# Clean-up of a raw multi-engine mixed-decay kernel: named chunk and group counts in the semaphore thresholds, merged tile-statistics helper, tidied prologue branch, reordered end of the Vector batch

A Trainium2 kernel in raw Bass, reviewed for correctness before it was run.

## The reference

~~~python
import numpy as np
import jax
import jax.numpy as jnp
def _softmax(x, axis=-1):
    return jax.nn.softmax(x, axis=axis)
def _gelu(x):
    return jax.nn.gelu(x, approximate=True)
def _silu(x):
    return jax.nn.silu(x)
def _sigmoid(x):
    return jax.nn.sigmoid(x)
def _layernorm(x, axis=-1, eps=1e-05):
    m = jnp.mean(x, axis=axis, keepdims=True)
    v = jnp.var(x, axis=axis, keepdims=True)
    return (x - m) / jnp.sqrt(v + eps)
def _scatter_add(tgt, idx, src, axis=0):
    return tgt.at[idx].add(src)
def _segment_sum(src, seg, n):
    return jax.ops.segment_sum(src, seg, n)
kernel_name = 'mk_prb_d1_jaxref_r2_836a6c'
def setup_inputs(seed: int=0):
    np.random.seed(seed)
    _w = jnp.asarray
    def _L0_attn_setup():
        import jax, jax.numpy as jnp
        import numpy as np
        N_EMBD = 512
        N_ATTN = 512
        N_HEAD = 16
        N_LAYER = 12
        LAYER_ID = 5
        CTX = 1024
        BATCH = 8
        HEAD_SIZE = N_ATTN // N_HEAD
        K_CLAMP = 60.0
        K_EPS = 1e-16
        def _time_decay_init():
            first = 1
            f1 = 3.0 + (LAYER_ID - first) / (N_LAYER - 1 - first) * (1.2 - 3.0)
            f2 = 0.65 + (LAYER_ID - first) / (N_LAYER - 1 - first) * (0.4 - 0.65)
            if LAYER_ID == first:
                f1 += 0.5
            if LAYER_ID == N_LAYER - 2:
                f2 = 0.4
            if LAYER_ID == N_LAYER - 1:
                f2 = 0.37
            h = np.arange(N_HEAD, dtype=np.float64)
            decay_speed = np.power(f2, h / (N_HEAD - 1) * 7) * f1
            return np.log(decay_speed).astype(np.float32)[:, None]
        key = jax.random.key(seed)
        ks = jax.random.split(key, 5)
        x = jax.random.normal(ks[0], (BATCH, CTX, N_EMBD), dtype=jnp.float32)
        tm = np.ones((1, 1, N_EMBD), dtype=np.float32)
        tm[0, 0, :N_EMBD // 2] = 0.0
        scale = 0.02
        return {'x': x, 'time_decay': jnp.asarray(_time_decay_init()), 'time_first': jnp.full((N_HEAD, 1), np.log(0.3), dtype=jnp.float32), 'time_mix': jnp.asarray(tm), 'Wk': jax.random.normal(ks[1], (N_ATTN, N_EMBD), dtype=jnp.float32) * scale, 'Wv': jax.random.normal(ks[2], (N_ATTN, N_EMBD), dtype=jnp.float32) * scale, 'Wr': jax.random.normal(ks[3], (N_ATTN, N_EMBD), dtype=jnp.float32) * scale, 'Wo': jax.random.normal(ks[4], (N_EMBD, N_ATTN), dtype=jnp.float32) * scale}
    _L0_attn_in = _L0_attn_setup()
    def _L0_ffn_setup():
        import jax, jax.numpy as jnp
        import numpy as np
        LN_EPS = 0.001
        EPS = 1e-05
        QB = 128.0
        def ste_round(x):
            return x + jax.lax.stop_gradient(jnp.round(x) - x)
        key = jax.random.key(seed)
        k1, k2 = jax.random.split(key)
        x = jax.random.normal(k1, (4, 4096, 512), dtype=jnp.float32)
        weight = jax.random.normal(k2, (512, 512), dtype=jnp.float32) * 0.02
        ln_gamma = jnp.ones((512,), dtype=jnp.float32)
        ln_beta = jnp.zeros((512,), dtype=jnp.float32)
        return {'x': x, 'weight': weight, 'ln_gamma': ln_gamma, 'ln_beta': ln_beta}
    _L0_ffn_in = _L0_ffn_setup()
    _d = {'L0_attn_x': _L0_attn_in['x'], 'L0_attn_time_decay': _L0_attn_in['time_decay'], 'L0_attn_time_first': _L0_attn_in['time_first'], 'L0_attn_time_mix': _L0_attn_in['time_mix'], 'L0_attn_Wk': _L0_attn_in['Wk'], 'L0_attn_Wv': _L0_attn_in['Wv'], 'L0_attn_Wr': _L0_attn_in['Wr'], 'L0_attn_Wo': _L0_attn_in['Wo'], 'L0_ffn_weight': _L0_ffn_in['weight'], 'L0_ffn_ln_gamma': _L0_ffn_in['ln_gamma'], 'L0_ffn_ln_beta': _L0_ffn_in['ln_beta']}
    _x0 = _d['L0_attn_x']
    _d['L0_attn_x'] = jax.random.normal(jax.random.fold_in(jax.random.key(seed), 1), (8, 1024, 512), dtype=_x0.dtype)
    del _x0
    return _d
def reference(L0_attn_x, L0_attn_time_decay, L0_attn_time_first, L0_attn_time_mix, L0_attn_Wk, L0_attn_Wv, L0_attn_Wr, L0_attn_Wo, L0_ffn_weight, L0_ffn_ln_gamma, L0_ffn_ln_beta):
    def _L0_attn_ref(x, time_decay, time_first, time_mix, Wk, Wv, Wr, Wo):
        import jax, jax.numpy as jnp
        import numpy as np
        N_EMBD = 512
        N_ATTN = 512
        N_HEAD = 16
        N_LAYER = 12
        LAYER_ID = 5
        CTX = 1024
        BATCH = 8
        HEAD_SIZE = N_ATTN // N_HEAD
        K_CLAMP = 60.0
        K_EPS = 1e-16
        def _time_decay_init():
            first = 1
            f1 = 3.0 + (LAYER_ID - first) / (N_LAYER - 1 - first) * (1.2 - 3.0)
            f2 = 0.65 + (LAYER_ID - first) / (N_LAYER - 1 - first) * (0.4 - 0.65)
            if LAYER_ID == first:
                f1 += 0.5
            if LAYER_ID == N_LAYER - 2:
                f2 = 0.4
            if LAYER_ID == N_LAYER - 1:
                f2 = 0.37
            h = np.arange(N_HEAD, dtype=np.float64)
            decay_speed = np.power(f2, h / (N_HEAD - 1) * 7) * f1
            return np.log(decay_speed).astype(np.float32)[:, None]
        B, T, C = x.shape
        H = time_decay.shape[0]
        D = Wk.shape[0] // H
        xs = jnp.pad(x, ((0, 0), (1, 0), (0, 0)))[:, :T]
        xm = x * time_mix + xs * (1.0 - time_mix)
        k = jnp.exp(jnp.minimum(xm @ Wk.T, K_CLAMP))
        v = xm @ Wv.T
        r = xm @ Wr.T
        kv = k * v
        lag = jnp.arange(T)[:, None] - jnp.arange(T)[None, :]
        dec = jnp.exp(time_decay[:, 0])[:, None, None]
        e = jnp.exp(-dec * jnp.maximum(lag - 1, 0).astype(jnp.float32))
        Wm = jnp.where(lag >= 1, e, 0.0)
        Wm = jnp.where(lag == 0, jnp.exp(time_first[:, 0])[:, None, None], Wm)
        kh = k.reshape(B, T, H, D)
        kvh = kv.reshape(B, T, H, D)
        wkv = jnp.einsum('htu,buhd->bthd', Wm, kvh).reshape(B, T, H * D)
        sum_k = jnp.einsum('htu,buhd->bthd', Wm, kh).reshape(B, T, H * D) + K_EPS
        rwkv = jax.nn.sigmoid(r) * wkv / sum_k
        return rwkv @ Wo.T
    def _L0_ffn_ref(x, weight, ln_gamma, ln_beta):
        import jax, jax.numpy as jnp
        import numpy as np
        LN_EPS = 0.001
        EPS = 1e-05
        QB = 128.0
        def ste_round(x):
            return x + jax.lax.stop_gradient(jnp.round(x) - x)
        mu = jnp.mean(x, axis=-1, keepdims=True)
        var = jnp.var(x, axis=-1, keepdims=True)
        xn = (x - mu) * jax.lax.rsqrt(var + LN_EPS) * ln_gamma + ln_beta
        beta = jnp.mean(jnp.abs(weight))
        w_q = jnp.clip(ste_round(weight / (beta + EPS)), -1.0, 1.0)
        gamma = jnp.max(jnp.abs(xn))
        xq = jnp.clip(xn * QB / gamma, -QB + EPS, QB - EPS)
        y = jnp.einsum('bsd,du->bsu', xq, w_q)
        return y * (gamma * beta / QB)
    x = L0_attn_x
    xn = _layernorm(x, axis=-1)
    x = x + _L0_attn_ref(xn, L0_attn_time_decay, L0_attn_time_first, L0_attn_time_mix, L0_attn_Wk, L0_attn_Wv, L0_attn_Wr, L0_attn_Wo) + _L0_ffn_ref(xn, L0_ffn_weight, L0_ffn_ln_gamma, L0_ffn_ln_beta)
    return x
_drawn_inputs = setup_inputs
def setup_inputs(seed=0):
    import zlib
    import numpy as np
    out = dict(_drawn_inputs(seed))
    spreads = {'L0_attn_time_first': (-1.2039728164672852, 0.6),
     'L0_ffn_ln_gamma': (1.0, 0.2),
     'L0_ffn_ln_beta': (0.0, 0.293)}
    factors = {'L0_attn_Wk': 4.094, 'L0_attn_Wr': 5.932}
    for name, (base, spread) in spreads.items():
        noise = np.random.default_rng([zlib.crc32(name.encode()), seed]).standard_normal(out[name].shape)
        drawn = base * np.exp(spread * noise) if base else spread * noise
        out[name] = jnp.asarray(drawn.astype(out[name].dtype))
    for name, factor in factors.items():
        out[name] = (out[name] * factor).astype(out[name].dtype)
    return out
~~~

## The kernel before

This version passed the check below.

Parts that the change does not touch are left out, as marked.

~~~python
from contextlib import ExitStack
import math
import concourse.bass as bass
from concourse import mybir
F32 = mybir.dt.float32
F32R = mybir.dt.float32r
ALU = mybir.AluOpType
ACT = mybir.ActivationFunctionType
AX = mybir.AxisListType
P = 128
TILE = 512
LN_EPS = 1e-5
FFN_LN_EPS = 1e-3
FFN_EPS = 1e-5
QB = 128.0
K_CLAMP = 60.0
K_EPS = 1e-16
POOL_CHUNKS, ACT_CHUNKS = (0, 1), (2, 3)
ROUND = 1.5 * 2.0 ** 23
SLOT_KINDS = ["ffn_own0", "ffn_other0", "mix_own1", "ffn_own1", "ffn_other1", "mix_next0"]
SLOTS = [(kind, ch) for kind in SLOT_KINDS for ch in range(4)]
STATS_ORDER = ["other0", "own1", "other1", "next0"]
FFN_AFTER = {4: "own0", 8: "other0", 16: "own1", 20: "other1"}
BANK_USES = {"A": ["attn0", "attn1"],
             "B": ["own0", "other0", "attn0", "own1", "other1", "attn1"]}
ATTN0_AFTER = 12
def mixed_decay_kernel(nc, x, time_decay, time_first, time_mix, Wk, Wv, Wr, Wo, Wf, ln_gamma, ln_beta, out):
    B, T, C = x.shape
    H = time_decay.shape[0]
    CH = C // P
    Q = TILE // P
    D = C // H
    HPC = P // D
    HALF = B // 2
    assert (CH, Q, T // TILE, 2 * HALF) == (4, 4, 2, B)
    GROUPS = 2 * CH * 3
    x_t = x.rearrange("b (t q p) c -> b t p q c", q=Q, p=P)
    out_t = out.rearrange("b (t q p) c -> b t p q c", q=Q, p=P)
    scratch = nc.dram_tensor("attn_scratch", (HALF, T, C), F32, kind="Internal").ap()
    scratch_t = scratch.rearrange("b (t q p) c -> b t p q c", q=Q, p=P)
    with ExitStack() as ctx:
        def sb(name, shape, dt=F32):
            return ctx.enter_context(nc.sbuf_tensor(name, shape, dt))
        def sem(name):
            return ctx.enter_context(nc.semaphore(name))
        names = ["k", "v", "r", "o"]
        WH = {n: sb(f"w{n}_hi", [P, CH, C], F32R) for n in names}
        WL = {n: sb(f"w{n}_lo", [P, CH, C], F32R) for n in names}
        WQ = sb("w_ternary", [P, CH, C], F32R)
        X = [sb(f"x{t}", [P, Q, C]) for t in range(2)]
        XN = sb("normed", [P, Q, C])
        ZA = sb("other", [P, Q, C])
        ZB = sb("parked", [P, Q, C])
        U = sb("evacuated", [P, 2, TILE])
        WS = sb("shifted_part", [P, 2, TILE])
        XH = [sb(f"xm_hi{t}", [P, CH, TILE], F32R) for t in range(2)]
        XL = [sb(f"xm_lo{t}", [P, CH, TILE], F32R) for t in range(2)]
        AH = sb("ffn_hi", [P, CH, TILE], F32R)
        AL = sb("ffn_lo", [P, CH, TILE], F32R)
        KV = sb("k_and_kv", [P, 2, 2, TILE])
        E = sb("gate", [P, 2, TILE])
        S = sb("scans", [P, 2, TILE + 1])
        RH = sb("rwkv_hi", [P, CH, TILE], F32R)
        RL = sb("rwkv_lo", [P, CH, TILE], F32R)
# ... lines 65 to 67 left out
        decay = sb("decay", [P, CH])
        first = sb("first", [P, CH])
        gam = sb("gamma_in", [P, CH])
        bet = sb("beta_in", [P, CH])
# ... lines 72 to 90 left out
        KVR = ctx.enter_context(nc.psum_tensor("kvr", [P, 3, TILE], F32))
        OUT = ctx.enter_context(nc.psum_tensor("out_banks", [P, Q, C], F32))
        TB = ctx.enter_context(nc.psum_tensor("transposed", [P, TILE], F32))
# ... lines 94 to 145 left out
        STEPS, MIX_STEPS = 9, 3
        CREDIT = 1
        RING = 2
        BANKS = 4
# ... lines 150 to 178 left out
        PROLOGUE = ["k", "v", "r", "slots", "o"]
        RAW = {"k": ZB, "v": ZA, "r": X[1], "o": KV[:, :, :, :].rearrange("p a b n -> p (a b) n")}
        block = ctx.enter_context(nc.Block())
        @block.sync
        def _(sp):
            for i, src in enumerate((time_mix.rearrange("a b (j p) -> (a b j) p", p=P),
                                     ln_gamma.rearrange("(j p) -> j p", p=P),
                                     ln_beta.rearrange("(j p) -> j p", p=P))):
                sp.dma_start(rows[i * CH:(i + 1) * CH, :], src).then_inc(s_small, 16)
            for i, src in enumerate((time_decay, time_first)):
                sp.dma_start(heads[i * CH:(i + 1) * CH, :],
                              src.rearrange("(j g) o -> j (g o)", g=HPC)).then_inc(s_small, 16)
            sp.dma_start(X[0][:, :, :], x_t[0, 0]).then_inc(s_x[0], 16)
            for i, (n, w) in enumerate(zip(names, (Wk, Wv, Wr, Wo))):
# ... lines 193 to 200 left out
            sp.dma_start(X[1][:, :, :], x_t[0, 1]).then_inc(s_x[1], 16)
            def batch(b, ph, is_last=False):
                own_dst, own_b = (scratch_t, b) if ph == "A" else (out_t, b)
                sp.wait_ge(pe_t, slots_before(b, ph, first_slot("ffn_other0") + CH))
# ... lines 205 to 220 left out
                if is_last:
                    for q in range(Q):
                        sp.wait_ge(dve_out, BANKS + bank_use(b, ph, "attn1") + q + 1)
                        sp.dma_start(out_t[b, 1][:, q, :], X[1][:, q, :]).then_inc(s_xst[1], 16)
                else:
                    sp.wait_ge(dve_out, BANKS + bank_use(b, ph, "attn1") + Q)
                    sp.dma_start(own_dst[own_b, 1], X[1][:, :, :]).then_inc(s_xst[1], 16)
                if ph == "B":
# ... lines 229 to 242 left out
        def _(pe):
            pe.sem_inc(pe_g, CREDIT)
            pe.sem_inc(pe_rw, BANKS - 1)
            pe.sem_inc(pe_ah, BANKS - 1)
            def transpose_slot(b, ph, n, src):
                _, ch = slot_of(ph, n)
                bank = first_banks[n] if ph == "P" else TB[:, :]
# ... lines 250 to 252 left out
                last.then_inc(pe_t, 1)
            pe.wait_ge(pool_id, 2)
            pe.wait_ge(s_small, 16 * 5)
            nc.tensor.transpose(TB[:, 0:3 * CH], rows[:, :], ident[0:3 * CH, 0:3 * CH]).then_inc(pe_c, 1)
            pe.wait_ge(dve_c, 2)
            nc.tensor.transpose(TB[:, 3 * CH:5 * CH], head_rows[:, :], ident[0:2 * CH, 0:2 * CH]).then_inc(pe_c, 1)
            unit = 0
            for n in PROLOGUE:
                if n == "slots":
                    pe.wait_ge(pool_xn, 1)
                    pe.wait_ge(dve_c, 3)
                    for m in range(CH):
                        transpose_slot(0, "P", m, XN)
                    continue
                pe.wait_ge(s_w[names.index(n)], 16)
                for ch in range(CH):
                    if unit >= len(weight_banks):
                        pe.wait_ge(dve_w, unit - len(weight_banks) + 1)
                    bank = weight_banks[unit % len(weight_banks)]
                    for j in range(C // P):
# ... lines 273 to 275 left out
                    unit += 1
            pe.wait_ge(dve_w, CH)
            pe.wait_ge(act_u, CH)
            def slot(b, ph, n):
                kind, _ = slot_of(ph, n)
                pe.wait_ge(act_u, slots_before(b, ph, n))
                if n % CH == 0:
                    if "other" in kind:
                        for normed in (pool_za, act_za):
                            pe.wait_ge(normed, 2 * b + int(kind[-1]) + 1)
                    else:
                        for normed in (pool_xn, act_xn):
                            pe.wait_ge(normed, CREDIT + normed_count(b, kind))
                transpose_slot(b, ph, n, ZA if "other" in kind else XN)
            def project(b, ph, g):
                c, m = divmod(g, 3)
                t, j = divmod(c, CH)
                w = names[m]
                if m:
                    pe.wait_ge(dve_w, (m + 1) * CH)
                pe.wait_ge((act_k, dve_kv, act_r)[m], CREDIT + 8 * b + c)
                for ch in range(CH):
                    if j == 0 and m == 0:
                        slot0 = first_slot("mix_own1") if t == 1 else -CH
                        pe.wait_ge(dve_lo, RING + slots_before(b, ph, slot0 + ch) + 1)
                    hi = WH[w][:, ch, j * P:(j + 1) * P]
                    lo = WL[w][:, ch, j * P:(j + 1) * P]
                    nc.tensor.matmul(KVR[:, m, :], hi, XH[t][:, ch, :], start=(ch == 0), stop=False)
                    nc.tensor.matmul(KVR[:, m, :], hi, XL[t][:, ch, :], start=False, stop=False)
                    last = nc.tensor.matmul(KVR[:, m, :], lo, XH[t][:, ch, :], start=False, stop=(ch == CH - 1))
                last.then_inc(pe_g, 1)
            def attn_out(b, ph, t):
                first_bank = bank_use(b, ph, f"attn{t}")
                pe.wait_ge(dve_w, 4 * CH)
                for j in range(CH):
                    pe.wait_ge(dve_rl, RING + 8 * b + 4 * t + j + 1)
                    for q in range(Q):
                        if j == 0:
                            pe.wait_ge(dve_out, first_bank + q + 1)
                        hi, lo = (r[:, j, q * P:(q + 1) * P] for r in (RH, RL))
                        nc.tensor.matmul(OUT[:, q, :], hi, WH["o"][:, j, :], start=(j == 0), stop=False)
                        nc.tensor.matmul(OUT[:, q, :], hi, WL["o"][:, j, :], start=False, stop=False)
                        last = nc.tensor.matmul(OUT[:, q, :], lo, WH["o"][:, j, :], start=False,
                                                stop=(j == CH - 1))
                        if j == CH - 1:
# ... lines 321 to 323 left out
            def ffn_out(b, what):
                first_bank = bank_use(b, "B", what)
                start_slot = first_slot(f"ffn_{what}")
                for ch in range(CH):
                    pe.wait_ge(dve_lo, RING + slots_before(b, "any", start_slot + ch) + 1)
                    for q in range(Q):
                        if ch == 0:
                            pe.wait_ge(dve_out, first_bank + q + 1)
                        nc.tensor.matmul(OUT[:, q, :], AH[:, ch, q * P:(q + 1) * P], WQ[:, ch, :],
                                         start=(ch == 0), stop=False)
                        last = nc.tensor.matmul(OUT[:, q, :], AL[:, ch, q * P:(q + 1) * P], WQ[:, ch, :],
                                                start=False, stop=(ch == CH - 1))
                        if ch == CH - 1:
                            last.then_inc(pe_out, 1)
                    if ch < CH - 1:
                        last.then_inc(pe_ah, 1)
            def batch(b, ph, is_last=False):
                for g in range(GROUPS):
                    n = slot_ahead(g, is_last)
                    if g == ATTN0_AFTER:
                        project(b, ph, g)
                        slot(b, ph, n)
                    else:
                        if n is not None:
                            slot(b, ph, n)
                        project(b, ph, g)
# ... lines 350 to 353 left out
                attn_out(b, ph, 1)
            with pe.Fori(0, HALF) as b:
                batch(b, "A")
            pe.wait_ge(act_q, 1)
            with pe.Fori(HALF, B - 1) as b:
                batch(b, "B")
            batch(B - 1, "B", is_last=True)
        @block.scalar
        def _(act):
            nc.scalar.preload_act_table_set("natural_log_exp_and_others")
            act.sem_inc(act_k, CREDIT)
            act.sem_inc(act_r, CREDIT)
            act.sem_inc(act_xn, 2 * CREDIT)
            def evacuate(b, ph, n):
                kind, ch = slot_of(ph, n)
# ... lines 369 to 373 left out
                if kind.startswith("mix"):
                    nc.scalar.activation(U[:, r, :], bank, ACT.Copy, scale=tmx[:, ch:ch + 1])
                    nc.scalar.activation(WS[:, r, :], bank, ACT.Copy,
                                         scale=tmx1[:, ch:ch + 1]).then_inc(act_u, 1)
                elif ph == "A":
                    nc.scalar.activation(U[:, r, :], bank, ACT.Identity, bias=bet[:, ch:ch + 1],
                                         scale=gam[:, ch:ch + 1]).then_inc(act_u, 1)
                else:
                    nc.scalar.activation(U[:, r, :], bank, ACT.Identity, bias=betq[:, ch:ch + 1],
                                         scale=gamq[:, ch:ch + 1]).then_inc(act_u, 1)
            def high_part(b, ph, n):
                kind, ch = slot_of(ph, n)
                if not is_split(ph, n):
                    return
                act.wait_ge(dve_x, splits_before(b, ph, n) + 1)
                if kind.startswith("mix"):
                    t = int(kind[-1])
                    if ph == "P":
                        pass
                    elif kind == "mix_own1":
                        act.wait_ge(pe_g, CREDIT + 24 * b)
                    else:
                        act.wait_ge(pe_g, CREDIT + 24 * b + 12)
                    dst = XH[t][:, ch, :]
                else:
                    f = 4 * (b - HALF) + ["ffn_own0", "ffn_other0", "ffn_own1", "ffn_other1"].index(kind)
                    if ch < CH - 1:
                        act.wait_ge(pe_ah, 3 * f + ch + 1)
                    else:
                        before = {"ffn_own0": "attn1", "ffn_other0": "own0", "ffn_own1": "attn0",
                                  "ffn_other1": "own1"}[kind]
                        if kind == "ffn_own0":
# ... lines 406 to 410 left out
            def normalise(b, kind):
                t = int(kind[-1])
                if "other" in kind:
                    tile, dst, src, stats = f"other{t}", ZA, ZA, oth
                else:
                    tile, dst, src, stats = ("own1" if t else "next0"), XN, X[t], own[:, t]
                ffn = kind.startswith("ffn")
                i = 4 * b if kind == "ffn_own0" else stats_number(b, tile)
                act.wait_ge(pool_step, STEPS + STEPS * i + (STEPS if ffn else MIX_STEPS))
                for q in ACT_CHUNKS:
                    last = nc.scalar.activation(dst[:, q, :], src[:, q, :], ACT.Identity,
                                                bias=stats[:, 2 * ffn + 1, q:q + 1],
                                                scale=stats[:, 2 * ffn, q:q + 1])
                last.then_inc(act_za if "other" in kind else act_xn, 1)
            NORMALISE_AT = {2: "ffn_other0", 6: "mix_own1", 14: "ffn_other1", 18: "mix_next0"}
            unit = 0
            for n in PROLOGUE:
# ... lines 428 to 438 left out
                    nc.scalar.activation(WH[n][:, ch, :], weight_banks[unit % len(weight_banks)],
                                         ACT.Copy).then_inc(act_w, 1)
                    unit += 1
                if n == "k":
                    act.wait_ge(dve_c, 3)
                    nc.scalar.activation(first[:, :], first[:, :], ACT.Exp)
                    nc.scalar.activation(decay[:, :], decay[:, :], ACT.Exp).then_inc(act_c, 1)
                    act.wait_ge(act_c, 1)
            def exp_k(b, c):
                act.wait_ge(pe_g, CREDIT + 24 * b + 3 * c + 1)
                act.wait_ge(dve_rl, 8 * b + c + 1)
                nc.scalar.activation(KV[:, c % 2, 0, :], KVR[:, 0, :], ACT.Exp).then_inc(act_k, 1)
            def exp_r(b, c):
                act.wait_ge(pe_g, CREDIT + 24 * b + 3 * c + 3)
                nc.scalar.activation(E[:, c % 2, :], KVR[:, 2, :], ACT.Exp, scale=-1.0).then_inc(act_r, 1)
                act.wait_ge(act_r, CREDIT + 8 * b + c + 1)
                nc.scalar.activation(E[:, c % 2, :], E[:, c % 2, :], ACT.Ln, bias=one_c[:, :]).then_inc(act_le, 1)
            def ln_sums(b, c):
                act.wait_ge(dve_sum, CREDIT + 8 * b + c + 1)
                nc.scalar.activation(KV[:, c % 2, 0, :], KV[:, c % 2, 0, :], ACT.Ln,
                                     bias=eps_k[:, :]).then_inc(act_ls, 1)
            def quotient(b, c):
                act.wait_ge(dve_l, 8 * b + c + 1)
                nc.scalar.activation(E[:, c % 2, :], E[:, c % 2, :], ACT.Exp, scale=-1.0).then_inc(act_y, 1)
            def rwkv_hi(b, ph, c):
                t, j = divmod(c, CH)
                act.wait_ge(dve_rw, 8 * b + c + 1)
                if j < CH - 1:
                    act.wait_ge(pe_rw, 3 * (2 * b + t) + j + 1)
                elif t == 1:
                    act.wait_ge(pe_out, bank_use(b, ph, "attn0") + Q)
                else:
                    act.wait_ge(pe_rw, 3 * (2 * b) + CH - 1)
                    if ph == "B":
                        act.wait_ge(pe_out, bank_use(b, ph, "own0"))
                nc.scalar.activation(RH[:, j, :], KV[:, c % 2, 1, :], ACT.Copy).then_inc(act_rh, 1)
            def batch(b, ph, is_last=False):
                last = None
                for g in range(GROUPS):
                    c, m = divmod(g, 3)
                    n = slot_ahead(g, is_last)
                    part1_first = ahead_of_part2(n)
                    if part1_first:
                        evacuate(b, ph, n)
                    if last is not None:
                        high_part(b, ph, last)
                    if n is not None and not part1_first:
                        evacuate(b, ph, n)
                    last = n
                    if g in NORMALISE_AT and not (is_last and NORMALISE_AT[g] == "mix_next0"):
                        normalise(b, NORMALISE_AT[g])
                    if m == 0:
                        exp_k(b, c)
                        if c:
                            ln_sums(b, c - 1)
                            if c == CH:
                                quotient(b, c - 1)
                                rwkv_hi(b, ph, c - 1)
                    elif m == 1 and c and c != CH:
                        quotient(b, c - 1)
                    elif m == 2:
                        if c and c != CH:
                            rwkv_hi(b, ph, c - 1)
                        if g == ATTN0_AFTER - 1:
                            high_part(b, ph, last)
                            last = None
                            normalise(b, "ffn_own1")
                        exp_r(b, c)
                ln_sums(b, 2 * CH - 1)
                if last is not None:
                    high_part(b, ph, last)
                quotient(b, 2 * CH - 1)
                rwkv_hi(b, ph, 2 * CH - 1)
                if not is_last:
                    normalise(b + 1, "ffn_own0")
            with act.Fori(0, HALF) as b:
                batch(b, "A")
            act.wait_ge(dve_q, 3)
            nc.scalar.activation(WQ[:, :, :], ZB[:, :, :], ACT.Sign, bias=round_c[:, :]).then_inc(act_q, 1)
            act.wait_ge(dve_s, 5)
            with act.Fori(HALF, B - 1) as b:
                batch(b, "B")
            batch(B - 1, "B", is_last=True)
        @block.vector
        def _(dve):
            V = nc.vector
            dve.sem_inc(dve_kv, CREDIT)
            dve.sem_inc(dve_sum, CREDIT)
            dve.sem_inc(dve_rl, RING)
            dve.sem_inc(dve_lo, RING)
            dve.sem_inc(dve_out, BANKS)
            V.memset(eps_k[:, :], K_EPS)
            V.memset(round_c[:, :], -ROUND)
            V.memset(one_c[:, :], 1.0)
            V.memset(half_neg[:, :], -0.5).then_inc(dve_c, 1)
            V.memset(mx[:, :], 0.0).then_inc(dve_mx, 1)
            def stats(i, src):
                dve.wait_ge(pool_step, max(STEPS * i, 1) if isinstance(i, int) else STEPS * i)
                if not isinstance(i, int) or i >= 1:
                    dve.wait_ge(dve_mv, i)
                for q in range(Q):
                    last = V.bn_stats(bnst[:, q, :], src[:, q, :])
                last.then_inc(dve_bn, 1)
                dve.wait_ge(dve_bn, i + 1)
                dve.sem_inc(dve_past, 1)
            def stats_of(i, src, place):
                stats(i, src)
                for q in range(Q):
                    last = V.bn_aggr(mv[:, place, q, :], bnst[:, q, :])
                last.then_inc(dve_mv, 1)
            dve.wait_ge(s_small, 16 * 5)
            V.tensor_copy(head_rows[:, :].rearrange("j (g d) -> j g d", g=HPC),
                          heads[:, :].rearrange("j (g o) -> j g o", o=1).to_broadcast([2 * CH, HPC, D])
                          ).then_inc(dve_c, 1)
            dve.wait_ge(s_x[0], 16)
            stats_of(0, X[0], 0)
            dve.wait_ge(pe_c, 2)
            for i, dst in enumerate((tmx, gam, bet, decay, first)):
                last = V.tensor_copy(dst[:, :], TB[:, i * CH:(i + 1) * CH])
            last.then_inc(dve_c, 1)
            dve.wait_ge(dve_c, 3)
            V.tensor_scalar(tmx1[:, :], tmx[:, :], -1.0, 1.0, ALU.mult, ALU.add).then_inc(dve_c, 1)
            def tile_stats(b, tile, is_last):
                if tile == "next0":
                    if is_last:
                        return
                    dve.wait_ge(s_x[0], 16 * b + 32)
                    src = X[0]
                elif tile == "own1":
                    dve.wait_ge(s_x[1], 16 * b + 16)
                    src = X[1]
                else:
                    dve.wait_ge(s_oth, 32 * b + 16 * (int(tile[-1]) + 1))
                    src = ZA
                stats_of(stats_number(b, tile), src, (STATS_ORDER.index(tile) + 1) % 2)
            def mix_or_clip(b, ph, n):
                kind, ch = slot_of(ph, n)
# ... lines 576 to 578 left out
                if kind.startswith("mix"):
# ... lines 580 to 583 left out
                    V.tensor_tensor(U[:, r, 1:TILE], U[:, r, 1:TILE], WS[:, r, 0:TILE - 1],
                                    ALU.add).then_inc(dve_x, 1)
                elif ph == "A":
                    if n == 0:
                        dve.wait_ge(dve_mx, b + 1)
                    col = n if n < first_slot("mix_own1") else n - CH
                    V.tensor_reduce(am[:, col:col + 1], U[:, r, :], AX.X, ALU.max,
                                    apply_absolute_value=True).then_inc(dve_lo, 1)
                else:
                    V.tensor_scalar(U[:, r, :], U[:, r, :], QB - FFN_EPS, -QB + FFN_EPS, ALU.min,
                                    ALU.max).then_inc(dve_x, 1)
            def low_part(b, ph, n):
                kind, ch = slot_of(ph, n)
                if not is_split(ph, n):
                    return
                dve.wait_ge(act_h, splits_before(b, ph, n) + 1)
                if kind.startswith("mix"):
                    t = int(kind[-1])
                    hi, lo = XH[t][:, ch, :], XL[t][:, ch, :]
                else:
# ... lines 604 to 606 left out
            for n in PROLOGUE:
                if n == "slots":
# ... lines 609 to 614 left out
                    V.tensor_reduce(sc[:, 0:1], ZB[:, :, :], AX.XY, ALU.add,
                                    apply_absolute_value=True).then_inc(dve_q, 1)
                    tile_stats(0, "other0", False)
                    dve.wait_ge(pool_sum, 1)
                    V.tensor_scalar(sc[:, 2:3], sc[:, 1:2], 1.0 / (C * C), None, ALU.mult).then_inc(dve_s, 1)
# ... lines 620 to 624 left out
                    V.tensor_scalar(ZB[:, :, :], ZB[:, :, :], sc[:, 4:5], ROUND, ALU.mult, ALU.add).then_inc(dve_q, 1)
                    continue
                for ch in range(CH):
                    dve.wait_ge(act_w, unit + 1)
                    V.tensor_tensor(WL[n][:, ch, :], weight_banks[unit % len(weight_banks)],
                                    WH[n][:, ch, :].bitcast(F32), ALU.subtract).then_inc(dve_w, 1)
                    unit += 1
            dve.wait_ge(act_c, 2)
            def clamp_k(b, c):
                dve.wait_ge(act_k, CREDIT + 8 * b + c + 1)
                V.tensor_scalar(KV[:, c % 2, 0, :], KV[:, c % 2, 0, :], math.exp(K_CLAMP), None,
                                ALU.min).then_inc(dve_min, 1)
            def recurrence(b, c):
                t, j = divmod(c, CH)
                kv = KV[:, c % 2]
                dve.wait_ge(pe_g, CREDIT + 24 * b + 3 * c + 2)
                dve.wait_ge(dve_min, 8 * b + c + 1)
                V.tensor_tensor(kv[:, 1, :], kv[:, 0, :], KVR[:, 1, :], ALU.mult).then_inc(dve_kv, 1)
                dve.wait_ge(dve_sum, CREDIT + 8 * b + c)
                if t == 0:
                    V.memset(S[:, :, 0:1], 0.0)
                else:
                    V.tensor_copy(S[:, :, 0:1], state[:, j, :].rearrange("p (a o) -> p a o", o=1))
                dec = decay[:, j:j + 1].to_broadcast([P, TILE])
                for i in range(2):
                    if i == 1:
                        dve.wait_ge(dve_kv, CREDIT + 8 * b + c + 1)
                    last = V.tensor_tensor_scan(S[:, i, 1:TILE + 1], dec, kv[:, i, :],
                                                0.0 if t == 0 else state[:, j, i:i + 1], ALU.mult, ALU.add)
                last.then_inc(dve_scan, 1)
                dve.wait_ge(dve_scan, 8 * b + c + 1)
                if t == 0:
                    V.tensor_copy(state[:, j, :].rearrange("p (a o) -> p a o", o=1), S[:, :, TILE:TILE + 1])
                V.scalar_tensor_tensor(kv, kv, first[:, j:j + 1], S[:, :, 0:TILE], ALU.mult,
                                       ALU.add).then_inc(dve_sum, 1)
            def denominator(b, c):
                dve.wait_ge(act_ls, 8 * b + c + 1)
                V.tensor_tensor(E[:, c % 2, :], E[:, c % 2, :], KV[:, c % 2, 0, :], ALU.add).then_inc(dve_l, 1)
            def rwkv(b, c):
                dve.wait_ge(act_y, 8 * b + c + 1)
                V.tensor_tensor(KV[:, c % 2, 1, :], KV[:, c % 2, 1, :], E[:, c % 2, :], ALU.mult).then_inc(dve_rw, 1)
            def rwkv_lo(b, c):
                dve.wait_ge(act_rh, 8 * b + c + 1)
                V.tensor_tensor(RL[:, c % CH, :], KV[:, c % 2, 1, :], RH[:, c % CH, :].bitcast(F32),
                                ALU.subtract).then_inc(dve_rl, 1)
            def add_out(b, ph, what, banks=None):
                use = bank_use(b, ph, what)
                t = int(what[-1])
                if what.startswith("attn") or what.startswith("own"):
                    tile = X[t]
                    for normed in (pool_xn, act_xn):
                        dve.wait_ge(normed, CREDIT + normed_count(b, f"ffn_own{t}"))
                else:
                    tile = ZB
# ... lines 679 to 688 left out
            STATS_AT = {4: "own1", 16: "next0"}
            ADDS_AT = {5: [("own0", [0])], 6: [("own0", [1])], 7: [("own0", [2, 3])],
# ... lines 691 to 693 left out
            def batch(b, ph, is_last=False):
                last = None
                for g in range(GROUPS):
                    c, m = divmod(g, 3)
                    n = slot_ahead(g, is_last)
                    if m == 2 and c and c != CH and g != ATTN0_AFTER - 1:
                        rwkv_lo(b, c - 1)
                    part1_first = ahead_of_part2(n)
                    if part1_first:
                        mix_or_clip(b, ph, n)
                    early = ph == "B" and g == GROUPS - 1 and not is_last
                    if early:
                        denominator(b, 2 * CH - 1)
                    if last is not None:
                        low_part(b, ph, last)
                    for what, banks in (ADDS_AT.get(g, ()) if ph == "B" else ()):
                        add_out(b, ph, what, banks)
                    if g == ATTN0_AFTER:
                        recurrence(b, CH - 1)
                    if n is not None and not part1_first:
                        mix_or_clip(b, ph, n)
                    last = n
                    if g == ATTN0_AFTER - 1:
                        low_part(b, ph, last)
                        last = None
                        rwkv_lo(b, c - 1)
                    if g in STATS_AT:
                        tile_stats(b, STATS_AT[g], is_last)
                    if m == 0:
                        clamp_k(b, c)
                        if c:
                            denominator(b, c - 1)
                            if c == CH:
                                rwkv(b, c - 1)
                                rwkv_lo(b, c - 1)
                                tile_stats(b, "other1", is_last)
                                add_out(b, ph, "attn0")
                    elif m == 1:
                        if c and c != CH:
                            rwkv(b, c - 1)
                        if c != CH - 1:
                            recurrence(b, c)
                if not early:
                    denominator(b, 2 * CH - 1)
                if last is not None:
                    low_part(b, ph, last)
                rwkv(b, 2 * CH - 1)
                rwkv_lo(b, 2 * CH - 1)
                if not is_last:
                    tile_stats(b + 1, "other0", is_last)
                add_out(b, ph, "attn1")
                if ph == "A":
                    dve.wait_ge(dve_lo, RING + slots_before(b, ph, first_slot("mix_next0")))
                    V.tensor_tensor(mx[:, :], mx[:, :], am[:, :], ALU.max).then_inc(dve_mx, 1)
            with dve.Fori(0, HALF) as b:
                batch(b, "A")
            dve.wait_ge(dve_mx, HALF + 1)
            V.tensor_reduce(sc[:, 5:6], mx[:, :], AX.X, ALU.max).then_inc(dve_s, 1)
            dve.wait_ge(pool_max, 1)
            V.reciprocal(sc[:, 3:4], sc[:, 6:7]).then_inc(dve_s, 1)
            V.scalar_tensor_tensor(sc[:, 7:8], sc[:, 6:7], 1.0 / QB, sc[:, 2:3], ALU.mult, ALU.mult)
            dve.wait_ge(dve_s, 4)
            V.tensor_scalar(gamq[:, :], gam[:, :], QB, sc[:, 3:4], ALU.mult, ALU.mult)
            V.tensor_scalar(betq[:, :], bet[:, :], QB, sc[:, 3:4], ALU.mult, ALU.mult).then_inc(dve_s, 1)
            dve.wait_ge(dve_s, 5)
            with dve.Fori(HALF, B - 1) as b:
                batch(b, "B")
            batch(B - 1, "B", is_last=True)
        @block.gpsimd
        def _(pool):
            G = nc.gpsimd
            pool.sem_inc(pool_step, STEPS)
            G.memset(ident[:, :], 0.0).then_inc(pool_id, 1)
            pool.wait_ge(pool_id, 1)
            G.affine_select(out=ident[:, :], in_=ident[:, :], compare_op=ALU.not_equal, fill=1.0, base=0,
                            pattern=[[-1, P]], channel_multiplier=1).then_inc(pool_id, 1)
            def step(i, k, instruction):
                instruction.then_inc(pool_step, 1)
                pool.wait_ge(pool_step, STEPS + i * STEPS + k)
                pool.sem_inc(pool_past, 1)
            def mix_scale(i, r, dst):
# ... lines 775 to 781 left out
            def ffn_scale(i, r, dst):
# ... lines 783 to 787 left out
                step(i, 8, G.tensor_tensor(dst[:, 2, :], st[:, 4, :], dst[:, 0, :], ALU.mult))
                step(i, STEPS, G.tensor_tensor(dst[:, 3, :], st[:, 5, :], dst[:, 2, :], ALU.mult))
            def normalise(dst, src, stats, ffn, done, chunks=POOL_CHUNKS):
                pool.sem_inc(pool_past, 1)
                for q in chunks:
# ... lines 793 to 805 left out
            def other(b, tile):
                mix_scale(*call(b, tile), oth)
                ffn_scale(*call(b, tile), oth)
                normalise(ZA, ZA, oth, 1, pool_za)
            def batch(b, is_last=False, other_ahead=True):
                mix_scale(*call(b, "own1"), own[:, 1])
                pool.wait_ge(pe_t, slots_before(b, "any", first_slot("ffn_own0") + CH))
                normalise(XN, X[1], own[:, 1], 0, pool_xn)
                ffn_scale(*call(b, "own1"), own[:, 1])
                pool.wait_ge(pe_t, slots_before(b, "any", first_slot("mix_own1") + CH))
                normalise(XN, X[1], own[:, 1], 1, pool_xn)
                other(b, "other1")
# ... lines 818 to 830 left out
            pool.wait_ge(dve_s, 3)
            G.partition_all_reduce(sc[:, 6:7], sc[:, 5:6], P, bass.bass_isa.ReduceOp.max).then_inc(pool_max, 1)
            other(HALF, "other0")
            with pool.Fori(HALF, B - 1) as b:
                batch(b)
            batch(B - 1, is_last=True)
_INS = ["L0_attn_x", "L0_attn_time_decay", "L0_attn_time_first", "L0_attn_time_mix", "L0_attn_Wk",
        "L0_attn_Wv", "L0_attn_Wr", "L0_attn_Wo", "L0_ffn_weight", "L0_ffn_ln_gamma", "L0_ffn_ln_beta"]
def kernel(**inputs):
# ... lines 840 to 844 left out
    for name in _INS:
        a = np.ascontiguousarray(inputs[name])
        arrays[f"in_{name}"] = a
        args.append(nc.dram_tensor(f"in_{name}", a.shape, mybir.dt.from_np(a.dtype), kind="ExternalInput").ap())
    shape = arrays["in_L0_attn_x"].shape
    result = nc.dram_tensor("out", shape, F32, kind="ExternalOutput").ap()
# ... lines 851 to 854 left out
~~~

## The change

The change replaces the literals 8 and 24 in semaphore thresholds with `CHUNKS` and `GROUPS`. It folds `stats` into `stats_of`, with a `first` flag for the only call that has no predecessor, and flattens the prologue case in `high_part`. In phase A the running maximum `mx` is now updated before the last attention output is added, so that Vector does this small step instead of first waiting for the output matmuls.

~~~diff
--- before.py
+++ after.py
@@ -32,9 +32,10 @@
     D = C // H
     HPC = P // D
     HALF = B // 2
     assert (CH, Q, T // TILE, 2 * HALF) == (4, 4, 2, B)
-    GROUPS = 2 * CH * 3
+    CHUNKS = 2 * CH
+    GROUPS = 3 * CHUNKS
     x_t = x.rearrange("b (t q p) c -> b t p q c", q=Q, p=P)
     out_t = out.rearrange("b (t q p) c -> b t p q c", q=Q, p=P)
     scratch = nc.dram_tensor("attn_scratch", (HALF, T, C), F32, kind="Internal").ap()
     scratch_t = scratch.rearrange("b (t q p) c -> b t p q c", q=Q, p=P)
@@ -292,9 +293,9 @@
                 t, j = divmod(c, CH)
                 w = names[m]
                 if m:
                     pe.wait_ge(dve_w, (m + 1) * CH)
-                pe.wait_ge((act_k, dve_kv, act_r)[m], CREDIT + 8 * b + c)
+                pe.wait_ge((act_k, dve_kv, act_r)[m], CREDIT + CHUNKS * b + c)
                 for ch in range(CH):
                     if j == 0 and m == 0:
                         slot0 = first_slot("mix_own1") if t == 1 else -CH
                         pe.wait_ge(dve_lo, RING + slots_before(b, ph, slot0 + ch) + 1)
@@ -307,9 +308,9 @@
             def attn_out(b, ph, t):
                 first_bank = bank_use(b, ph, f"attn{t}")
                 pe.wait_ge(dve_w, 4 * CH)
                 for j in range(CH):
-                    pe.wait_ge(dve_rl, RING + 8 * b + 4 * t + j + 1)
+                    pe.wait_ge(dve_rl, RING + CHUNKS * b + 4 * t + j + 1)
                     for q in range(Q):
                         if j == 0:
                             pe.wait_ge(dve_out, first_bank + q + 1)
                         hi, lo = (r[:, j, q * P:(q + 1) * P] for r in (RH, RL))
@@ -387,14 +388,12 @@
                     return
                 act.wait_ge(dve_x, splits_before(b, ph, n) + 1)
                 if kind.startswith("mix"):
                     t = int(kind[-1])
-                    if ph == "P":
-                        pass
-                    elif kind == "mix_own1":
-                        act.wait_ge(pe_g, CREDIT + 24 * b)
-                    else:
-                        act.wait_ge(pe_g, CREDIT + 24 * b + 12)
+                    if kind == "mix_own1":
+                        act.wait_ge(pe_g, CREDIT + GROUPS * b)
+                    elif ph != "P":
+                        act.wait_ge(pe_g, CREDIT + GROUPS * b + GROUPS // 2)
                     dst = XH[t][:, ch, :]
                 else:
                     f = 4 * (b - HALF) + ["ffn_own0", "ffn_other0", "ffn_own1", "ffn_other1"].index(kind)
                     if ch < CH - 1:
@@ -444,26 +443,26 @@
                     nc.scalar.activation(first[:, :], first[:, :], ACT.Exp)
                     nc.scalar.activation(decay[:, :], decay[:, :], ACT.Exp).then_inc(act_c, 1)
                     act.wait_ge(act_c, 1)
             def exp_k(b, c):
-                act.wait_ge(pe_g, CREDIT + 24 * b + 3 * c + 1)
-                act.wait_ge(dve_rl, 8 * b + c + 1)
+                act.wait_ge(pe_g, CREDIT + GROUPS * b + 3 * c + 1)
+                act.wait_ge(dve_rl, CHUNKS * b + c + 1)
                 nc.scalar.activation(KV[:, c % 2, 0, :], KVR[:, 0, :], ACT.Exp).then_inc(act_k, 1)
             def exp_r(b, c):
-                act.wait_ge(pe_g, CREDIT + 24 * b + 3 * c + 3)
+                act.wait_ge(pe_g, CREDIT + GROUPS * b + 3 * c + 3)
                 nc.scalar.activation(E[:, c % 2, :], KVR[:, 2, :], ACT.Exp, scale=-1.0).then_inc(act_r, 1)
-                act.wait_ge(act_r, CREDIT + 8 * b + c + 1)
+                act.wait_ge(act_r, CREDIT + CHUNKS * b + c + 1)
                 nc.scalar.activation(E[:, c % 2, :], E[:, c % 2, :], ACT.Ln, bias=one_c[:, :]).then_inc(act_le, 1)
             def ln_sums(b, c):
-                act.wait_ge(dve_sum, CREDIT + 8 * b + c + 1)
+                act.wait_ge(dve_sum, CREDIT + CHUNKS * b + c + 1)
                 nc.scalar.activation(KV[:, c % 2, 0, :], KV[:, c % 2, 0, :], ACT.Ln,
                                      bias=eps_k[:, :]).then_inc(act_ls, 1)
             def quotient(b, c):
-                act.wait_ge(dve_l, 8 * b + c + 1)
+                act.wait_ge(dve_l, CHUNKS * b + c + 1)
                 nc.scalar.activation(E[:, c % 2, :], E[:, c % 2, :], ACT.Exp, scale=-1.0).then_inc(act_y, 1)
             def rwkv_hi(b, ph, c):
                 t, j = divmod(c, CH)
-                act.wait_ge(dve_rw, 8 * b + c + 1)
+                act.wait_ge(dve_rw, CHUNKS * b + c + 1)
                 if j < CH - 1:
                     act.wait_ge(pe_rw, 3 * (2 * b + t) + j + 1)
                 elif t == 1:
                     act.wait_ge(pe_out, bank_use(b, ph, "attn0") + Q)
@@ -503,13 +502,13 @@
                             high_part(b, ph, last)
                             last = None
                             normalise(b, "ffn_own1")
                         exp_r(b, c)
-                ln_sums(b, 2 * CH - 1)
+                ln_sums(b, CHUNKS - 1)
                 if last is not None:
                     high_part(b, ph, last)
-                quotient(b, 2 * CH - 1)
-                rwkv_hi(b, ph, 2 * CH - 1)
+                quotient(b, CHUNKS - 1)
+                rwkv_hi(b, ph, CHUNKS - 1)
                 if not is_last:
                     normalise(b + 1, "ffn_own0")
             with act.Fori(0, HALF) as b:
                 batch(b, "A")
@@ -531,28 +530,26 @@
             V.memset(round_c[:, :], -ROUND)
             V.memset(one_c[:, :], 1.0)
             V.memset(half_neg[:, :], -0.5).then_inc(dve_c, 1)
             V.memset(mx[:, :], 0.0).then_inc(dve_mx, 1)
-            def stats(i, src):
-                dve.wait_ge(pool_step, max(STEPS * i, 1) if isinstance(i, int) else STEPS * i)
-                if not isinstance(i, int) or i >= 1:
+            def stats_of(i, src, place, first=False):
+                if not first:
+                    dve.wait_ge(pool_step, STEPS * i)
                     dve.wait_ge(dve_mv, i)
                 for q in range(Q):
                     last = V.bn_stats(bnst[:, q, :], src[:, q, :])
                 last.then_inc(dve_bn, 1)
                 dve.wait_ge(dve_bn, i + 1)
                 dve.sem_inc(dve_past, 1)
-            def stats_of(i, src, place):
-                stats(i, src)
                 for q in range(Q):
                     last = V.bn_aggr(mv[:, place, q, :], bnst[:, q, :])
                 last.then_inc(dve_mv, 1)
             dve.wait_ge(s_small, 16 * 5)
             V.tensor_copy(head_rows[:, :].rearrange("j (g d) -> j g d", g=HPC),
                           heads[:, :].rearrange("j (g o) -> j g o", o=1).to_broadcast([2 * CH, HPC, D])
                           ).then_inc(dve_c, 1)
             dve.wait_ge(s_x[0], 16)
-            stats_of(0, X[0], 0)
+            stats_of(0, X[0], 0, first=True)
             dve.wait_ge(pe_c, 2)
             for i, dst in enumerate((tmx, gam, bet, decay, first)):
                 last = V.tensor_copy(dst[:, :], TB[:, i * CH:(i + 1) * CH])
             last.then_inc(dve_c, 1)
@@ -630,42 +627,42 @@
                                     WH[n][:, ch, :].bitcast(F32), ALU.subtract).then_inc(dve_w, 1)
                     unit += 1
             dve.wait_ge(act_c, 2)
             def clamp_k(b, c):
-                dve.wait_ge(act_k, CREDIT + 8 * b + c + 1)
+                dve.wait_ge(act_k, CREDIT + CHUNKS * b + c + 1)
                 V.tensor_scalar(KV[:, c % 2, 0, :], KV[:, c % 2, 0, :], math.exp(K_CLAMP), None,
                                 ALU.min).then_inc(dve_min, 1)
             def recurrence(b, c):
                 t, j = divmod(c, CH)
                 kv = KV[:, c % 2]
-                dve.wait_ge(pe_g, CREDIT + 24 * b + 3 * c + 2)
-                dve.wait_ge(dve_min, 8 * b + c + 1)
+                dve.wait_ge(pe_g, CREDIT + GROUPS * b + 3 * c + 2)
+                dve.wait_ge(dve_min, CHUNKS * b + c + 1)
                 V.tensor_tensor(kv[:, 1, :], kv[:, 0, :], KVR[:, 1, :], ALU.mult).then_inc(dve_kv, 1)
-                dve.wait_ge(dve_sum, CREDIT + 8 * b + c)
+                dve.wait_ge(dve_sum, CREDIT + CHUNKS * b + c)
                 if t == 0:
                     V.memset(S[:, :, 0:1], 0.0)
                 else:
                     V.tensor_copy(S[:, :, 0:1], state[:, j, :].rearrange("p (a o) -> p a o", o=1))
                 dec = decay[:, j:j + 1].to_broadcast([P, TILE])
                 for i in range(2):
                     if i == 1:
-                        dve.wait_ge(dve_kv, CREDIT + 8 * b + c + 1)
+                        dve.wait_ge(dve_kv, CREDIT + CHUNKS * b + c + 1)
                     last = V.tensor_tensor_scan(S[:, i, 1:TILE + 1], dec, kv[:, i, :],
                                                 0.0 if t == 0 else state[:, j, i:i + 1], ALU.mult, ALU.add)
                 last.then_inc(dve_scan, 1)
-                dve.wait_ge(dve_scan, 8 * b + c + 1)
+                dve.wait_ge(dve_scan, CHUNKS * b + c + 1)
                 if t == 0:
                     V.tensor_copy(state[:, j, :].rearrange("p (a o) -> p a o", o=1), S[:, :, TILE:TILE + 1])
                 V.scalar_tensor_tensor(kv, kv, first[:, j:j + 1], S[:, :, 0:TILE], ALU.mult,
                                        ALU.add).then_inc(dve_sum, 1)
             def denominator(b, c):
-                dve.wait_ge(act_ls, 8 * b + c + 1)
+                dve.wait_ge(act_ls, CHUNKS * b + c + 1)
                 V.tensor_tensor(E[:, c % 2, :], E[:, c % 2, :], KV[:, c % 2, 0, :], ALU.add).then_inc(dve_l, 1)
             def rwkv(b, c):
-                dve.wait_ge(act_y, 8 * b + c + 1)
+                dve.wait_ge(act_y, CHUNKS * b + c + 1)
                 V.tensor_tensor(KV[:, c % 2, 1, :], KV[:, c % 2, 1, :], E[:, c % 2, :], ALU.mult).then_inc(dve_rw, 1)
             def rwkv_lo(b, c):
-                dve.wait_ge(act_rh, 8 * b + c + 1)
+                dve.wait_ge(act_rh, CHUNKS * b + c + 1)
                 V.tensor_tensor(RL[:, c % CH, :], KV[:, c % 2, 1, :], RH[:, c % CH, :].bitcast(F32),
                                 ALU.subtract).then_inc(dve_rl, 1)
             def add_out(b, ph, what, banks=None):
                 use = bank_use(b, ph, what)
@@ -702,9 +699,9 @@
                     if part1_first:
                         mix_or_clip(b, ph, n)
                     early = ph == "B" and g == GROUPS - 1 and not is_last
                     if early:
-                        denominator(b, 2 * CH - 1)
+                        denominator(b, CHUNKS - 1)
                     if last is not None:
                         low_part(b, ph, last)
                     for what, banks in (ADDS_AT.get(g, ()) if ph == "B" else ()):
                         add_out(b, ph, what, banks)
@@ -733,19 +730,19 @@
                             rwkv(b, c - 1)
                         if c != CH - 1:
                             recurrence(b, c)
                 if not early:
-                    denominator(b, 2 * CH - 1)
+                    denominator(b, CHUNKS - 1)
                 if last is not None:
                     low_part(b, ph, last)
-                rwkv(b, 2 * CH - 1)
-                rwkv_lo(b, 2 * CH - 1)
+                rwkv(b, CHUNKS - 1)
+                rwkv_lo(b, CHUNKS - 1)
                 if not is_last:
                     tile_stats(b + 1, "other0", is_last)
-                add_out(b, ph, "attn1")
                 if ph == "A":
                     dve.wait_ge(dve_lo, RING + slots_before(b, ph, first_slot("mix_next0")))
                     V.tensor_tensor(mx[:, :], mx[:, :], am[:, :], ALU.max).then_inc(dve_mx, 1)
+                add_out(b, ph, "attn1")
             with dve.Fori(0, HALF) as b:
                 batch(b, "A")
             dve.wait_ge(dve_mx, HALF + 1)
             V.tensor_reduce(sc[:, 5:6], mx[:, :], AX.X, ALU.max).then_inc(dve_s, 1)
~~~

## The check

The check is the build for the chip, then a run in the instruction-level simulator with its race detector on. The run must end, and the outputs must be finite and agree with the reference within bounds. The ways it can end:

A. it passes
B. a data race: two accesses to the same memory (SBUF, PSUM or DRAM) that nothing orders, a PSUM bank conflict among them
C. a semaphore race: a wait that different increments can meet, or an increment or clear that is not ordered with a wait and can change what the wait sees
D. deadlock or hang: instructions wait on each other for ever, whether the build finds the cycle, the simulator stops, or the run times out
E. NaN or inf turns up in an output or on the way
F. wrong values: finite, but they differ from the reference by more than the check allows
G. a read of memory that was never written or still holds another tile's data, or an access out of bounds
H. the build refuses the kernel: no space, an operand or instruction that the hardware rules do not allow, or a check of the builder such as low-precision accumulation
I. the chip stops the program with an error

## The review, before the run

**Thresholds.** The assert fixes `CH == 4`, so `CHUNKS` is 8, `GROUPS` is 24 and `GROUPS // 2` is 12.
- Each replaced term keeps its value: `CREDIT + GROUPS * b + 3 * c + 2` is the old `CREDIT + 24 * b + 3 * c + 2`, and `CHUNKS - 1` is 7.
- PE makes 24 `pe_g` increments per batch. Vector makes 8 `dve_rl`, `dve_kv`, `dve_sum` and `dve_scan` increments per batch, so the strides match.
- Lines that keep literals, such as `3 * (2 * b + t) + j + 1`, are untouched and still agree.

**`high_part`.** The old code skipped the `pe_g` wait in phase "P". The new code tests `kind == "mix_own1"` first, so the two differ only if a prologue slot is `mix_own1`. The prologue slots fill `XH[0]`: `project` for t = 0 uses `slot0 = -CH`, the four slots before the batch. Their kind therefore ends in 0 and still skips the wait.

**`stats_of`.** The sequence is unchanged: `bn_stats` ×4, `dve_bn`, wait `i + 1`, `dve_past`, `bn_aggr` ×4, `dve_mv`.
- For i ≥ 1 the waits are the same, because `max(STEPS * i, 1)` equals `STEPS * i`. For a loop-register i they were already `STEPS * i` and `dve_mv` ≥ i.
- The prologue `tile_stats(0, "other0", False)` is call 1. It waits for `pool_step` ≥ 9, which the initial `pool.sem_inc(pool_step, STEPS)` supplies, and for `dve_mv` ≥ 1.
- Only call 0 loses a wait, `pool_step` ≥ 1. That wait was met by the first GpSimd instruction, with no GpSimd memory access before it, so it ordered no data. `bnst` and `mv` have no earlier user, and `X[0]` is covered by `dve.wait_ge(s_x[0], 16)`.
- The parameter `first` shadows the SBUF tensor only inside this helper, which does not use the tensor. `recurrence` and the `enumerate` line still see the tensor.
- No visible line calls the removed `stats`.

**Moved `add_out(b, ph, "attn1")`.** This place deserves the least trust, since it is the only reordering of engine work. Phase B skips the `mx` block, so only phase A changes.
- Deadlock: the wait now ahead of `add_out` is on `dve_lo`, which Vector itself increments. It asks for RING plus the slots before `mix_next0`: with 4 prologue slots, that is 2 + 4 + 24b + 20. All 24 slots of the batch have been issued by then, the last through `low_part(b, ph, last)`. The wait needs nothing from the attention output.
- `am`: its 16 columns are written by the `tensor_reduce` instructions that increment `dve_lo`, so that wait orders them before `mx` reads them.
- Reuse of `am` and `mx` in the next batch is held by `dve.wait_ge(dve_mx, b + 1)` at n = 0. The memset plus one increment per batch gives exactly that count. `HALF + 1` after the loop also matches.
- Lost ordering: the `dve_mx` wait used to imply that the previous `add_out` had finished, and now does not. `add_out` touches `X[1]` and `OUT`.
- `X[1]` is still safe. It is stored only after `dve_out` reaches `BANKS + bank_use + Q`, and the next statistics on it wait for `s_x[1]`.
- `OUT` is still safe, because PE waits on `dve_out` at `first_bank + q + 1` before it overwrites a bank. Nothing visible outside Vector waits on `dve_mx`.
- `rwkv_lo` and `tile_stats(b + 1, "other0")` still precede the `mx` instruction, so its completion still covers them.

**Numerics, layout and space.** No operand, dtype, shape or allocation changes. The maximum covers the same values, and the attention sum is the same addition.

The remaining doubt is an omitted line that uses `stats` or relies on the old tail order; no visible line suggests one.

Chances: A 0.94, B 0.02, C 0.01, D 0.01, E 0.002, F 0.005, G 0.003, H 0.008, I 0.002.

Forecast: A

## The result

The version passed the check.

## Which parts matter

Each of these was run through the same check:

- the change without its part at lines 391 to 461 (from `if ph == "P":`) of the kernel before: passed the check
- the change without its part at lines 640 to 655 (from `dve.wait_ge(pe_g, CREDIT + 24 * b + 3 * c + 2)`) of the kernel before: passed the check
- the change without its part at lines 661 to 748 (from `dve.wait_ge(act_ls, 8 * b + c + 1)`) of the kernel before: passed the check

## Why

**Thresholds.** The assert `(CH, Q, T // TILE, 2 * HALF) == (4, 4, 2, B)` fixes `CH` at 4. `CHUNKS` is therefore 8, `GROUPS` is 24 and `GROUPS // 2` is 12, and every rewritten wait asks for the same number as before.

Two runs support this. Leaving out the part at 391 to 461 or the part at 640 to 655 mixes literals and names across engines, and both versions passed. A likely slip is the wrong name in one place. `CHUNKS * b` in the `pe_g` wait of `exp_k`, `exp_r` or `recurrence` would be too small from batch 1 on, so Scalar or Vector could read `KVR` before PE had finished it (not run).

**`high_part`.** The old code skipped the `pe_g` wait in phase "P". The new code would add a wait only if a prologue slot had kind `mix_own1`. Even then, with batch 0 as in `transpose_slot(0, "P", m, XN)`, the threshold is `CREDIT + GROUPS * 0`, which is 1, and `pe.sem_inc(pe_g, CREDIT)` supplies it at the start. Testing `mix_own1` first is harmless either way. Dropping `elif ph != "P"` in favour of a bare `else` would ask for 13 in the prologue, before PE has projected anything, and would be expected to hang (not run).

**`stats_of`.** Only call 0 loses a wait, for `pool_step` of at least 1. That value came from `pool.sem_inc(pool_step, STEPS)`, GpSimd's first instruction, so the wait ordered no memory access. Later calls keep `STEPS * i` and `dve_mv`, which protect the reuse of `bnst` and `mv`. The `dve_bn` wait between `bn_stats` and `bn_aggr` stays. Losing it would leave a same-engine read after write unordered. The Trainium skill's page "VectorE: DVE Perf Modes" states that the pipeline drain does not make such a read safe. This part was not left out in any run.

**The moved `add_out(b, ph, "attn1")`.** In phase A the order is now the `dve_lo` wait, the `mx` update, then `add_out`.
- The sixteen `am` columns are ordered before the `mx` read by `dve.wait_ge(dve_lo, RING + slots_before(b, ph, first_slot("mix_next0")))`. Vector issued those increments earlier in its own stream, so the wait needs nothing from PE's `attn_out`.
- The next batch's first write of `am` waits at n = 0 on `dve.wait_ge(dve_mx, b + 1)`. The memset gives one increment and each batch one more, so that value means the previous batch's `mx` update is done. `HALF + 1` after the loop fits the same count.
- The `mx` update reads and writes only `mx` and `am`, while `add_out` works on `X[1]` and `OUT`, so exchanging them moves no value between them.
- `OUT` and `X[1]` are protected by `dve_out`: PE waits for `first_bank + q + 1` before it writes a bank. SP waits for `BANKS + bank_use(b, ph, "attn1") + Q` before it stores the tile. Neither waits on `dve_mx`.

Leaving out the part at 661 to 748 restores the old order, and that version passed as well. Both orders are sound under the check. Moving the `mx` block up without its `dve_lo` wait would have dropped the wait that names the `am` writes and left the read to rest on later Vector waits, such as the `dve_bn` wait in `tile_stats(b + 1, "other0", is_last)` (not run).

**Not settled.** The definitions of `slots_before`, `slot_ahead` and `stats_number`, and part of `add_out`, are in lines left out. The passes agree with the readings above but do not prove each separately. Whether the new order shortens the run is not shown.

## On a chip

The simulator pass says nothing about the speed of the new order, nor about a run on silicon, where, by the Trainium skill's page "PSUM — Partial Sum Buffer", two engines on one bank and quadrant at once raise an error and are not arbitrated. For `KVR` and `OUT` that separation rests in part on the `pe_g`, `act_k`, `dve_kv`, `act_r` and `dve_out` waits shown, whose values the change keeps; the lines of `add_out` in which Vector reads `OUT` are left out.

## The review in hindsight

The forecast was right. Two steps decided it: turning the names back into 8, 24 and 12 under the assert, and working through the moved `add_out`. In the second, the review showed that the wait now ahead of it "needs nothing from the attention output", named the ordering that the move gives up, and then found what still guards `X[1]` and `OUT`. The run without the part at 661 to 748 agrees that the order of the two blocks does not matter for correctness.

One step was weaker than it needed to be. For `high_part` the review argued that the prologue slots' "kind therefore ends in 0", an inference from `slot0 = -CH`, since `slot_of` is left out. A number closes it without knowing the kind: at batch 0 the `mix_own1` threshold is `CREDIT`, which `pe.sem_inc(pe_g, CREDIT)` already supplies.

## What to carry to other kernels

When literals in semaphore thresholds become names, put the numbers back under the kernel's asserts and compare each wait with its old value and its increments per trip. When a block on one engine moves past another, list what its waits need, which buffers each block touches, and what the old order implied through a later semaphore, then find the wait that still guards each buffer. When a helper loses a wait, ask which memory access that wait ordered; if the increment came before any access and any wait on the engine that makes it, it ordered none.
